# Self-attention softmax handoff between the PE and the Scalar engine split into two head groups

A Trainium2 kernel in raw Bass, reviewed for correctness before it was run.

## The reference

~~~python
import numpy as np
import jax
import jax.numpy as jnp
def _softmax(x, axis=-1):
    return jax.nn.softmax(x, axis=axis)
def _gelu(x):
    return jax.nn.gelu(x, approximate=True)
def _silu(x):
    return jax.nn.silu(x)
def _sigmoid(x):
    return jax.nn.sigmoid(x)
def _layernorm(x, axis=-1, eps=1e-05):
    m = jnp.mean(x, axis=axis, keepdims=True)
    v = jnp.var(x, axis=axis, keepdims=True)
    return (x - m) / jnp.sqrt(v + eps)
def _scatter_add(tgt, idx, src, axis=0):
    return tgt.at[idx].add(src)
def _segment_sum(src, seg, n):
    return jax.ops.segment_sum(src, seg, n)
kernel_name = 'mk_decoder_postln_d1_seqx_r8_7f679b'
def setup_inputs(seed: int=0):
    np.random.seed(seed)
    _w = jnp.asarray
    def _rec_inputs():
        import jax
        import jax.numpy as jnp
        _rk = jax.random.key(seed)
        x = -0.0002928 + 1 * jax.random.normal(jax.random.fold_in(_rk, 1), (16, 64, 256), jnp.float32)
        _lenS = 64 - jax.random.randint(jax.random.fold_in(_rk, 7), (16,), 0, max(1, 64 // 4) + 1, jnp.int32)
        _lenS2 = 64 - jax.random.randint(jax.random.fold_in(_rk, 8), (16,), 0, max(1, 64 // 4) + 1, jnp.int32)
        _ctx_2048P = jax.random.normal(jax.random.fold_in(_rk, 11), (16, 16, 256), jnp.float32)
        _ctx_2048c = jax.random.dirichlet(jax.random.fold_in(_rk, 511), 0.3 * jnp.ones((16,), jnp.float32), (16, 64))
        _ctx_2048t = jnp.einsum('bsk,bkd->bsd', _ctx_2048c, _ctx_2048P)
        _ctx_2048t = _ctx_2048t * jax.lax.rsqrt(jnp.mean(jnp.square(_ctx_2048t)) + 1e-12) * 0.953939
        ctx_2048 = -1.39393e-06 + 0.999914 * (_ctx_2048t + 0.3 * jax.random.normal(jax.random.fold_in(_rk, 611), (16, 64, 256), jnp.float32))
        return (x, ctx_2048)
    x, ctx_2048 = _rec_inputs()
    def _L0_attn_setup():
        import math
        import jax, jax.numpy as jnp
        import numpy as np
        HIDDEN = 256
        HEADS = 16
        HEAD_DIM = HIDDEN // HEADS
        key = jax.random.key(seed)
        kx, kq, kk, kv, ko = jax.random.split(key, 5)
        s = 1.0 / math.sqrt(HIDDEN)
        return {'x': jax.random.normal(kx, (2, 256, HIDDEN), dtype=jnp.float32), 'Wq': jax.random.normal(kq, (HIDDEN, HIDDEN), dtype=jnp.float32) * s, 'Wk': jax.random.normal(kk, (HIDDEN, HIDDEN), dtype=jnp.float32) * s, 'Wv': jax.random.normal(kv, (HIDDEN, HIDDEN), dtype=jnp.float32) * s, 'Wo': jax.random.normal(ko, (HIDDEN, HIDDEN), dtype=jnp.float32) * s}
    _L0_attn_all = _L0_attn_setup()
    _L0_attn_in = {k: v for k, v in _L0_attn_all.items() if k in ('Wq', 'Wk', 'Wv', 'Wo')}
    del _L0_attn_all
    def _L0_xattn_setup():
        import math
        import jax, jax.numpy as jnp
        import numpy as np
        N_HEADS = 8
        CHANNELS = 64
        K_CH = CHANNELS // N_HEADS
        THETA = 10000.0
        def _rope_freqs(length, dim):
            inv_freq = 1.0 / THETA ** (jnp.arange(0, dim, 2, dtype=jnp.float32) / dim)
            f = jnp.arange(length, dtype=jnp.float32)[:, None] * inv_freq[None, :]
            return jnp.concatenate([f, f], axis=-1)
        def _apply_rotary(pos, t):
            half = t.shape[-1] // 2
            rot = jnp.concatenate([-t[..., half:], t[..., :half]], axis=-1)
            return t * jnp.cos(pos) + rot * jnp.sin(pos)
        def _proj(inp, W, b):
            return jnp.einsum('oc,bct->bot', W, inp) + b[None, :, None]
        key = jax.random.key(seed)
        ks = jax.random.split(key, 10)
        B, C, T = (4, CHANNELS, 256)
        bound = math.sqrt(6.0 / (C + C))
        def w(k):
            return jax.random.uniform(k, (C, C), jnp.float32, -bound, bound)
        return {'x': jax.random.normal(ks[0], (B, C, T), jnp.float32), 'c': jax.random.normal(ks[1], (B, C, T), jnp.float32), 'Wq': w(ks[2]), 'bq': jnp.zeros((C,), jnp.float32), 'Wk': w(ks[3]), 'bk': jnp.zeros((C,), jnp.float32), 'Wv': w(ks[4]), 'bv': jnp.zeros((C,), jnp.float32), 'Wo': w(ks[5]), 'bo': jnp.zeros((C,), jnp.float32)}
    _L0_xattn_all = _L0_xattn_setup()
    _L0_xattn_in = {k: v for k, v in _L0_xattn_all.items() if k in ('Wq', 'bq', 'Wk', 'bk', 'Wv', 'bv', 'Wo', 'bo')}
    del _L0_xattn_all
    def _L0_ffn_setup():
        import jax, jax.numpy as jnp
        import numpy as np
        B, S, D = (4, 256, 256)
        E, F, K = (8, 128, 2)
        SF = 128
        EPS = 1e-06
        def _rmsnorm(x, w, eps=EPS):
            var = jnp.mean(x * x, axis=-1, keepdims=True)
            return x * jax.lax.rsqrt(var + eps) * w
        key = jax.random.key(seed)
        ks = jax.random.split(key, 9)
        g = lambda k, shape, scale: jax.random.normal(k, shape, jnp.float32) * scale
        return {'x': g(ks[0], (B, S, D), 1.0), 'rms_weight': jnp.ones((D,), jnp.float32), 'router_w': g(ks[1], (D, E), 0.02), 'w_gate': g(ks[2], (E, D, F), 0.02), 'w_up': g(ks[3], (E, D, F), 0.02), 'w_down': g(ks[4], (E, F, D), 0.02), 'sw_gate': g(ks[5], (D, SF), 0.02), 'sw_up': g(ks[6], (D, SF), 0.02), 'sw_down': g(ks[7], (SF, D), 0.02)}
    _L0_ffn_all = _L0_ffn_setup()
    _L0_ffn_in = {k: v for k, v in _L0_ffn_all.items() if k in ('rms_weight', 'router_w', 'w_gate', 'w_up', 'w_down', 'sw_gate', 'sw_up', 'sw_down')}
    del _L0_ffn_all
    return {'x': x, 'ctx_2048': ctx_2048, 'L0_attn_Wq': _L0_attn_in['Wq'], 'L0_attn_Wk': _L0_attn_in['Wk'], 'L0_attn_Wv': _L0_attn_in['Wv'], 'L0_attn_Wo': _L0_attn_in['Wo'], 'L0_xattn_Wq': _L0_xattn_in['Wq'], 'L0_xattn_bq': _L0_xattn_in['bq'], 'L0_xattn_Wk': _L0_xattn_in['Wk'], 'L0_xattn_bk': _L0_xattn_in['bk'], 'L0_xattn_Wv': _L0_xattn_in['Wv'], 'L0_xattn_bv': _L0_xattn_in['bv'], 'L0_xattn_Wo': _L0_xattn_in['Wo'], 'L0_xattn_bo': _L0_xattn_in['bo'], 'L0_ffn_rms_weight': _L0_ffn_in['rms_weight'], 'L0_ffn_router_w': _L0_ffn_in['router_w'], 'L0_ffn_w_gate': _L0_ffn_in['w_gate'], 'L0_ffn_w_up': _L0_ffn_in['w_up'], 'L0_ffn_w_down': _L0_ffn_in['w_down'], 'L0_ffn_sw_gate': _L0_ffn_in['sw_gate'], 'L0_ffn_sw_up': _L0_ffn_in['sw_up'], 'L0_ffn_sw_down': _L0_ffn_in['sw_down']}
def reference(x, ctx_2048, L0_attn_Wq, L0_attn_Wk, L0_attn_Wv, L0_attn_Wo, L0_xattn_Wq, L0_xattn_bq, L0_xattn_Wk, L0_xattn_bk, L0_xattn_Wv, L0_xattn_bv, L0_xattn_Wo, L0_xattn_bo, L0_ffn_rms_weight, L0_ffn_router_w, L0_ffn_w_gate, L0_ffn_w_up, L0_ffn_w_down, L0_ffn_sw_gate, L0_ffn_sw_up, L0_ffn_sw_down):
    import jax
    import jax.numpy as jnp
    def _L0_attn_ref(x, Wq, Wk, Wv, Wo):
        import math
        import jax, jax.numpy as jnp
        import numpy as np
        HIDDEN = 256
        HEADS = 16
        HEAD_DIM = HIDDEN // HEADS
        B, T, _ = x.shape
        q = x @ Wq.T
        k = x @ Wk.T
        v = x @ Wv.T
        q = q.reshape(B, T, HEADS, HEAD_DIM).transpose(0, 2, 1, 3)
        k = k.reshape(B, T, HEADS, HEAD_DIM).transpose(0, 2, 1, 3)
        v = v.reshape(B, T, HEADS, HEAD_DIM).transpose(0, 2, 1, 3)
        scale = 1.0 / math.sqrt(HEAD_DIM)
        attn = jnp.einsum('bhqd,bhkd->bhqk', q, k) * scale
        attn = jax.nn.softmax(attn, axis=-1)
        out = jnp.einsum('bhqk,bhkd->bhqd', attn, v)
        out = out.transpose(0, 2, 1, 3).reshape(B, T, HIDDEN)
        return out @ Wo.T
    def _L0_xattn_ref(x, c, Wq, bq, Wk, bk, Wv, bv, Wo, bo):
        import math
        import jax, jax.numpy as jnp
        import numpy as np
        N_HEADS = 8
        CHANNELS = 64
        K_CH = CHANNELS // N_HEADS
        THETA = 10000.0
        def _rope_freqs(length, dim):
            inv_freq = 1.0 / THETA ** (jnp.arange(0, dim, 2, dtype=jnp.float32) / dim)
            f = jnp.arange(length, dtype=jnp.float32)[:, None] * inv_freq[None, :]
            return jnp.concatenate([f, f], axis=-1)
        def _apply_rotary(pos, t):
            half = t.shape[-1] // 2
            rot = jnp.concatenate([-t[..., half:], t[..., :half]], axis=-1)
            return t * jnp.cos(pos) + rot * jnp.sin(pos)
        def _proj(inp, W, b):
            return jnp.einsum('oc,bct->bot', W, inp) + b[None, :, None]
        b, _, t_t = x.shape
        t_s = c.shape[2]
        q_emb = _rope_freqs(t_t, K_CH)
        k_emb = _rope_freqs(t_s, K_CH)
        def split_heads(t):
            return t.reshape(b, N_HEADS, K_CH, t.shape[2]).transpose(0, 1, 3, 2)
        q = split_heads(_proj(x, Wq, bq))
        k = split_heads(_proj(c, Wk, bk))
        v = split_heads(_proj(c, Wv, bv))
        q = _apply_rotary(q_emb, q)
        k = _apply_rotary(k_emb, k)
        scores = jnp.einsum('bhtc,bhsc->bhts', q, k) / math.sqrt(K_CH)
        p_attn = jax.nn.softmax(scores, axis=-1)
        out = jnp.einsum('bhts,bhsc->bhtc', p_attn, v)
        out = out.transpose(0, 1, 3, 2).reshape(b, N_HEADS * K_CH, t_t)
        return _proj(out, Wo, bo)
    def _L0_ffn_ref(x, rms_weight, router_w, w_gate, w_up, w_down, sw_gate, sw_up, sw_down):
        import jax, jax.numpy as jnp
        import numpy as np
        B, S, D = (4, 256, 256)
        E, F, K = (8, 128, 2)
        SF = 128
        EPS = 1e-06
        def _rmsnorm(x, w, eps=EPS):
            var = jnp.mean(x * x, axis=-1, keepdims=True)
            return x * jax.lax.rsqrt(var + eps) * w
        b, s, d = x.shape
        e = router_w.shape[1]
        h = _rmsnorm(x, rms_weight)
        ht = h.reshape(-1, d)
        t = ht.shape[0]
        logits = ht @ router_w
        probs = jax.nn.softmax(logits, axis=-1)
        topv, topi = jax.lax.top_k(probs, K)
        topv = topv / jnp.sum(topv, axis=-1, keepdims=True)
        w_dense = jnp.zeros((t, e), ht.dtype).at[jnp.arange(t)[:, None], topi].set(topv)
        g = jnp.einsum('td,edf->tef', ht, w_gate)
        u = jnp.einsum('td,edf->tef', ht, w_up)
        eo = jnp.einsum('tef,efd->ted', jax.nn.silu(g) * u, w_down)
        moe = jnp.einsum('te,ted->td', w_dense, eo)
        sh = jax.nn.silu(ht @ sw_gate) * (ht @ sw_up) @ sw_down
        return (moe + sh).reshape(b, s, d)
    x = _layernorm(x + _L0_attn_ref(x, L0_attn_Wq, L0_attn_Wk, L0_attn_Wv, L0_attn_Wo), axis=-1)
    x = _layernorm(x + _L0_xattn_ref(x, ctx_2048, L0_xattn_Wq, L0_xattn_bq, L0_xattn_Wk, L0_xattn_bk, L0_xattn_Wv, L0_xattn_bv, L0_xattn_Wo, L0_xattn_bo), axis=-1)
    x = _layernorm(x + _L0_ffn_ref(x, L0_ffn_rms_weight, L0_ffn_router_w, L0_ffn_w_gate, L0_ffn_w_up, L0_ffn_w_down, L0_ffn_sw_gate, L0_ffn_sw_up, L0_ffn_sw_down), axis=-1)
    return x
_drawn_inputs = setup_inputs
def setup_inputs(seed=0):
    import zlib
    import numpy as np
    out = dict(_drawn_inputs(seed))
    spreads = {'L0_xattn_bq': (0.0, 0.429),
     'L0_xattn_bk': (0.0, 0.768),
     'L0_xattn_bv': (0.0, 0.8),
     'L0_xattn_bo': (0.0, 0.8),
     'L0_ffn_rms_weight': (1.0, 0.6)}
    factors = {'L0_ffn_router_w': 7.084,
     'L0_ffn_w_gate': 6.242,
     'L0_ffn_w_up': 6.136,
     'L0_ffn_w_down': 6.151,
     'L0_ffn_sw_gate': 4.494,
     'L0_ffn_sw_up': 4.394,
     'L0_ffn_sw_down': 4.429}
    for name, (base, spread) in spreads.items():
        noise = np.random.default_rng([zlib.crc32(name.encode()), seed]).standard_normal(out[name].shape)
        drawn = base * np.exp(spread * noise) if base else spread * noise
        out[name] = jnp.asarray(drawn.astype(out[name].dtype))
    for name, factor in factors.items():
        out[name] = (out[name] * factor).astype(out[name].dtype)
    return out
~~~

## The kernel before

This version passed the check below.

Parts that the change does not touch are left out, as marked.

~~~python
from contextlib import ExitStack
import numpy as np
import concourse.bass as bass
from concourse import mybir
F32 = mybir.dt.float32
F32R = mybir.dt.float32r
ALU = mybir.AluOpType
ACT = mybir.ActivationFunctionType
AX = mybir.AxisListType
P = 128
B, C, D = 16, 64, 256
NTOK = B * C
NPAIR = B // 2
H, HD = 16, 16
XH, XD = 8, 8
NE, F = 8, 128
LN_EPS, RMS_EPS = 1e-5, 1e-6
XROW = 32
MAXROW = 24
CREDIT = 32
def done(n):
    return n + 1 + CREDIT
def free(n, depth):
    return n + 1 + CREDIT - depth
def constant_block():
# ... lines 26 to 33 left out
    blocks["signrow"] = np.broadcast_to(np.where(p % XD < XD // 2, -1.0, 1.0), (P, P))
    blocks["signcol"] = np.where(p % XD < XD // 2, -1.0, 1.0)[:, None]
    blocks["headmask"] = (p[:, None] // HD == np.arange(8)[None, :])
    blocks["fold"] = (p[:, None] % C == np.arange(C)[None, :])
    blocks["sameb"] = (p[:, None] // C == p[None, :] // C)
    blocks["onescol"] = (p % XROW == MAXROW)[:, None]
    sel = np.zeros((P, 2, 2, 2, 2, P))
    for w, parts in enumerate(((0, 0, 1), (0, 1, 0))):
        for b in range(2):
            for h in range(XH):
                for c, part in enumerate(parts):
                    for d in range(XD):
                        sel[64 * b + XD * h + d, w, b, h // 4, part, XROW * (h % 4) + XD * c + d] = 1
    at, cols = {}, 0
    for k, v in blocks.items():
        at[k] = (cols, cols + v.shape[1])
        cols += v.shape[1]
    return np.concatenate([np.asarray(v, np.float32) for v in blocks.values()], axis=1), at, sel.reshape(P, -1).astype(np.float32)
def build(nc, I, out):
    _, CAT, _ = constant_block()
    ncon = max(v[1] for v in CAT.values())
    ctx = ExitStack()
    with ctx:
        def sb(name, shape, dt=F32):
            return ctx.enter_context(nc.sbuf_tensor("b_" + name, shape, dt))
        def sem(name):
            return ctx.enter_context(nc.semaphore(name))
        bank = ctx.enter_context(nc.psum_tensor("bank", [P, 8, 512], F32))
        con = sb("con", [P, ncon])
        K = lambda k: con[:, CAT[k][0]:CAT[k][1]]
        x_sb = sb("x", [P, NPAIR, D])
        sel_r = sb("sel_r", [P, 16, P], F32R)
        sameb_r = sb("sameb_r", [P, P], F32R)
        cx = sb("cx", [P, NPAIR, D])
        xw = sb("xw", [P, 5, P])
        xwo = sb("xwo", [P, 2, C])
        xb = sb("xb", [P, 5])
        bvb = sb("bvb", [P, 4 * C])
        rmsw = sb("rmsw", [P, D])
        rw = sb("rw", [P, 2, P])
        rw_r = sb("rw_r", [P, 2, 2, P], F32R)
        ysum = sb("ysum", [P, 2, D])
        stats = sb("stats", [P, 2, 6])
        mv = sb("mv", [P, 2, 2])
        rstd = sb("rstd", [P, 2])
        wait_here = sb("wait_here", [P, 1])
        half = sb("half", [P, 4])
        kmx = sb("kmx", [P, 4, XH, D], F32R)
        qx = sb("qx", [P, 4, 2, D], F32R)
        kstage = sb("kstage", [P, 2, 2, D], F32R)
        rope = sb("rope", [P, 2, 2, D])
        roped = sb("roped", [P, 2, D])
        hilo = sb("hilo", [P, 2, 2, 2, D], F32R)
        cst = sb("cst", [P, D])
        vst = sb("vst", [P, 2, 2, 2, XH, XROW])
        nmax = sb("nmax", [P, 2, 2, 2, 4])
        mrow = sb("mrow", [4, 2, 2, D], F32R)
        ld_x, ld_w = [sem("ld_x0"), sem("ld_x1")], [sem("ld_wq"), sem("ld_wkv")]
        ld_xn, ld_c, ld_f = sem("ld_xn"), sem("ld_c"), sem("ld_f")
        ld_ctx, ld_f2 = sem("ld_ctx"), sem("ld_f2")
        zeroed = sem("zeroed")
        vbd_zero = sem("vbd_zero")
        consts_ready = sem("consts_ready")
        p0_mm, p0_act, p0_dve = sem("p0_mm"), sem("p0_act"), sem("p0_dve")
        credit = {}
        def dsem(name):
            credit[name] = sem(name)
            return credit[name]
        dve_link, pool_link = sem("dve_link"), sem("pool_link")
        a_st, a_km, a_qm, a_vbd = dsem("a_st"), [dsem("a_km0"), dsem("a_km1")], dsem("a_qm"), dsem("a_vbd")
        a_s1, a_max, a_shift, a_s2, a_pt, a_pv = dsem("a_s1"), dsem("a_max"), dsem("a_shift"), dsem("a_s2"), dsem("a_pt"), dsem("a_pv")
        a_on, a_t, a_ot, a_y = dsem("a_on"), dsem("a_t"), dsem("a_ot"), dsem("a_y")
        bn_done = dsem("bn_done")
        a_var, a_rstd, a_x1, a_sum = dsem("a_var"), dsem("a_rstd"), dsem("a_x1"), dsem("a_sum")
        x_pq, x_pk, x_ropes, x_roped, x_hi, x_lo = (dsem("x_pq"), dsem("x_pk"), dsem("x_ropes"), dsem("x_roped"),
                                                    dsem("x_hi"), dsem("x_lo"))
        x_spread = [dsem("x_spread_q"), dsem("x_spread_k")]
        x_stack = [dsem("x_stack_q"), dsem("x_stack_k")]
        x_cst, x_v, x_vst = dsem("x_cst"), dsem("x_v"), dsem("x_vst")
        x_km = [[sem(f"x_km{s}_{hp}") for hp in range(2)] for s in range(4)]
        x_mrow = [sem(f"x_mrow{s}") for s in range(8)]
        x_s1, x_max, x_mt, x_mte = dsem("x_s1"), dsem("x_max"), dsem("x_mt"), dsem("x_mte")
        x_s2, x_exp, x_pv, x_norm = dsem("x_s2"), dsem("x_exp"), dsem("x_pv"), dsem("x_norm")
        x_n1, x_n2 = dsem("x_n1"), dsem("x_n2")
        x_y, x_ysum, x_var, x_rstd, x_x2 = dsem("x_y"), dsem("x_ysum"), dsem("x_var"), dsem("x_rstd"), dsem("x_x2")
        x_sq, x_rr, x_h, x_ht, x_hhi, x_hlo = dsem("x_sq"), dsem("x_rr"), dsem("x_h"), dsem("x_ht"), dsem("x_hhi"), dsem("x_hlo")
        f_lt, f_lte, f_lg, f_lsub, f_exp, f_w = dsem("f_lt"), dsem("f_lte"), dsem("f_lg"), dsem("f_lsub"), dsem("f_exp"), dsem("f_w")
        f_wtp, f_wT, f_wb = dsem("f_wtp"), dsem("f_wT"), dsem("f_wb")
        f_wrow = [sem("f_wrow0"), sem("f_wrow1")]
        f_whi, f_wlo, f_ahi, f_alo = dsem("f_whi"), dsem("f_wlo"), dsem("f_ahi"), dsem("f_alo")
        f_gu, f_silu, f_prod, f_act, f_dn = [dsem("f_gu0"), dsem("f_gu1")], dsem("f_silu"), dsem("f_prod"), dsem("f_act"), dsem("f_dn")
        f_sum, f_var, f_rstd, f_o, st_out = dsem("f_sum"), dsem("f_var"), dsem("f_rstd"), dsem("f_o"), sem("st_out")
        rw_ready = sem("rw_ready")
        x_consts = sem("x_consts")
        credited = sem("credited")
        scopeA = ctx.enter_context(ExitStack())
        def sbA(name, shape, dt=F32):
            return scopeA.enter_context(nc.sbuf_tensor("a_" + name, shape, dt))
        QT = sbA("QT", [P, 2, NTOK])
        KT = sbA("KT", [P, 2, NTOK])
        V = sbA("V", [P, NPAIR, D])
        wo = sbA("wo", [P, 2, D])
        qst, kst = sbA("qst", [P, 2, 2, P]), sbA("kst", [P, 2, 2, P])
        vbd = sbA("vbd", [P, 2, H, 2, HD + 1])
        negmax = sbA("negmax", [P, 2, H])
        shift = sbA("shift", [P, 2, H, C], F32R)
        pt = sbA("pt", [P, 2, H, C])
        rsum = sbA("rsum", [P, 2, 8, 2])
        on = sbA("on", [P, 2, 2, 8, HD])
        ot = sbA("ot", [P, 2, 2, 2, C])
        scope0 = scopeA.enter_context(ExitStack())
        xT = scope0.enter_context(nc.sbuf_tensor("p_xT", [P, 2, NTOK], F32))
        wqkv = scope0.enter_context(nc.sbuf_tensor("p_wqkv", [P, 3, 2, D], F32))
        sel = scope0.enter_context(nc.sbuf_tensor("p_sel", [P, 16, P], F32))
        scope0.close()
        masked = sbA("masked", [P, 2, 2, 2, 8, P])
        qm, km = [masked[:, 1 - u, 0] for u in range(2)], [masked[:, 1 - u, 1] for u in range(2)]
        scopeA.close()
        hT = sb("hT", [P, 2, 2, NTOK], F32R)
        wgu = sb("wgu", [P, NE + 1, 2, 2, F])
        wdn = sb("wdn", [P, NE + 1, D])
        scopeX = ctx.enter_context(ExitStack())
        def sbX(name, shape, dt=F32):
            return scopeX.enter_context(nc.sbuf_tensor("x_" + name, shape, dt))
        px = sbX("px", [P, 2, 4, 2, D])
        tn = sbX("tn", [P, 2, 16, 32])
        rs = sbX("rs", [P, 2, 16])
        onx = sbX("onx", [P, 4, 2, D])
        sq = sbX("sq", [P, D])
        ms = sbX("ms", [P, 2])
        rr = sbX("rr", [P, 2])
        hx = sbX("hx", [P, 2, D])
        scopeX.close()
        scopeF = ctx.enter_context(ExitStack())
        def sbF(name, shape, dt=F32):
            return scopeF.enter_context(nc.sbuf_tensor("f_" + name, shape, dt))
        kflat = kmx[:].rearrange("p s h k -> p (s h k)")
        WE, WRING = 4 * F + D, 3
        w_r = kflat[:, 0:2 * WRING * WE].rearrange("p (s r n) -> p s r n", s=WRING, r=2)
        act_r = kflat[:, 2 * WRING * WE:2 * WRING * WE + 2048].rearrange("p (s r n) -> p s r n", s=2, r=2)
        sl = sbF("sl", [P, 2, 512])
        act = sbF("act", [P, 2, 512])
        pr = sbF("pr", [P, 2, 512])
# ... lines 177 to 265 left out
        NI = 2 * (NE + 1)
        GU = (3, 5)
        ACC = (2, 7, 1, 0)
# ... lines 269 to 334 left out
        def _(pool):
# ... lines 336 to 354 left out
            def a_step(n, k):
                if valid(k, n, 1, NPAIR):
                    u = (k + 1) % 2
                    pool.wait_ge(a_s2, free(n + 1, 2))
                    for gr in range(2):
                        g.tensor_tensor(qm[u][:, gr],
                                        QT[:, gr, bass.ds((n + 1) * P, P)].rearrange("p (o t) -> p o t", o=1).to_broadcast((P, 8, P)),
                                        K("headmask").rearrange("p (h o) -> p h o", o=1).to_broadcast((P, 8, P)),
                                        ALU.mult).then_inc(a_qm, 1)
                if valid(k, n, -2, NPAIR):
                    u = k % 2
                    pool.wait_ge(a_var, done(n - 2))
                    rstd_of(mv[:, u, 1:2], 1, rstd[:, u:u + 1], 1).then_inc(a_rstd, 1)
                if valid(k, n, 2, NPAIR):
                    u = k % 2
                    pool.wait_ge(a_s1, free(n + 2, 2))
                    if isinstance(n, int) and n == -1:
                        pool.wait_ge(p0_mm, 12)
                    g.tensor_tensor(km[u][:, 1],
                                    KT[:, 1, bass.ds((n + 2) * P, P)].rearrange("p (o t) -> p o t", o=1).to_broadcast((P, 8, P)),
                                    K("headmask").rearrange("p (h o) -> p h o", o=1).to_broadcast((P, 8, P)),
                                    ALU.mult).then_inc(a_km[1], 1)
            a_step.links = 2
            def x_step(m, k):
                if k % 2 and valid(k, m, 3):
                    n = pair_of(m, k, 3)
                    for w in range(2):
                        pool.wait_ge(x_ropes, done(2 * n + w))
                        pool.wait_ge(x_lo, free(2 * n + w, 2))
                        g.tensor_tensor(roped[:, w], rope[:, w, 0], rope[:, w, 1], ALU.add).then_inc(x_roped, 1)
                    for w in range(2):
                        pool.wait_ge(x_hi, done(2 * n + w))
                        g.tensor_tensor(hilo[:, ((k + 3) // 2) % 2, w, 1], roped[:, w], hilo[:, ((k + 3) // 2) % 2, w, 0].bitcast(F32),
                                        ALU.subtract).then_inc(x_lo, 1)
                if k % 2 == 0 and valid(k, m, -4):
                    n = pair_of(m, k, -4)
                    pool.wait_ge(x_var, done(n))
                    rstd_of(mv[:, 0, 1:2], 1, rstd[:, 0:1], 1).then_inc(x_rstd, 1)
                if k % 2 == 0 and valid(k, m, -4):
                    n, u = pair_of(m, k, -4), ((k - 4) // 2) % 2
                    pool.wait_ge(x_sq, done(n))
                    link(g.tensor_tensor(ms[:, u:u + 1], ms[:, u:u + 1], half[:, 3:4], ALU.mult))
                    rstd_of(ms[:, u:u + 1], 2, rr[:, u:u + 1], 1).then_inc(x_rr, 1)
            x_step.links = 2 + 4
            def split_weights(ei):
                pool.wait_ge(f_whi, done(ei))
                e = expert(ei)
                g.tensor_tensor(w_r[:, ei % WRING, 1, 0:4 * F], wgu[:, e].rearrange("p u c f -> p (u c f)"),
                                w_r[:, ei % WRING, 0, 0:4 * F].bitcast(F32), ALU.subtract)
                g.tensor_tensor(w_r[:, ei % WRING, 1, 4 * F:WE], wdn[:, e], w_r[:, ei % WRING, 0, 4 * F:WE].bitcast(F32),
                                ALU.subtract).then_inc(f_wlo, 1)
            a_step(-2, -2)
            def f_weights():
                split_weights(0)
                split_weights(1)
            nothing = lambda: None
            all_steps(pool, link, a_step, x_step, nothing, f_weights, nothing, nothing)
            for ei in range(1, NE + 1):
                e = expert(ei)
                if ei < NE:
                    split_weights(ei + 1)
                pool.wait_ge(f_wrow[e % 2], 16 * (e // 2 + 1))
                pool.wait_ge(f_act, free(2 * e + 3, 4))
                g.partition_broadcast(wb[:, e % 2, :], wrow[0:1, e % 2, :]).then_inc(f_wb, 1)
            for b in range(NPAIR // 2):
                pool.wait_ge(f_var, done(b))
                t = slice(2 * b, 2 * b + 2)
                rstd_of(fmv[:, t, 1], 1, frstd[:, t], 2).then_inc(f_rstd, 1)
        @block.scalar
        def _(sc):
            a = nc.scalar
            def a_step(n, k):
                if valid(k, n, 0, NPAIR):
                    u = k % 2
                    sc.wait_ge(a_pv, free(n, 2))
                    for b in range(2):
                        t = slice(64 * b, 64 * b + 64)
                        last = a.copy(vbd[t, u, :, b, 0:HD], V[t, bass.ds(n, 1), :].rearrange("p o (h d) -> p (o h) d", h=H))
                    last.then_inc(a_vbd, 1)
                    sc.wait_ge(a_s2, done(n))
                    a.activation(pt[:, u].rearrange("p h q -> p (h q)"), bank[:, 2:4, :].rearrange("p a b -> p (a b)"),
                                 ACT.Exp, scale=float(HD) ** -0.5).then_inc(a_pt, 1)
                if valid(k, n, 2, NPAIR):
                    u, tok = k % 2, bass.ds((n + 2) * P, P)
                    sc.wait_ge(a_s2, free(n + 2, 2))
                    a.copy(qst[:, u], QT[:, :, tok]).then_inc(a_st, 1)
                    a.copy(kst[:, u], KT[:, :, tok]).then_inc(a_st, 1)
                if valid(k, n, -1, NPAIR):
                    u = (k - 1) % 2
                    sc.wait_ge(a_t, done(n - 1))
                    sc.wait_ge(a_y, free(n - 1, 2))
                    a.copy(ot[:, u].rearrange("p h b q -> p b h q"),
                           bank[:, 5, 0:256].rearrange("p (b h q) -> p b h q", b=2, h=2)).then_inc(a_ot, 1)
            evac_phase0(sc, lambda o, i: a.copy(o, i), p0_act, 0, 8)
            sc.wait_ge(p0_dve, 4)
            sc.wait_ge(p0_act, 4)
            sc.wait_ge(vbd_zero, 1)
            sc.wait_ge(credited, 1)
            a_step(-2, -2)
            evac_phase0(sc, lambda o, i: a.copy(o, i), p0_act, 8, 12)
            sc.wait_ge(p0_dve, 6)
            sc.wait_ge(p0_act, 6)
            def evac_m(m, k, gr):
                sc.wait_ge(x_mt, done(2 * m + gr))
                wait_mrow_free(sc, m, k, gr)
                a.copy(mrow[:, k % 2, gr, :], bank[0:4, 2, 0:256]).then_inc(x_mte, 1)
            def x_step(m, k):
                for t in range(8):
                    mb, kb, tb = s2_tile(m, k, t)
                    if valid(kb, mb, 0):
                        i = 8 * mb + tb
                        sc.wait_ge(x_s2, done(i))
                        if tb % 4 == 0:
                            sc.wait_ge(x_pv, free(2 * mb + tb // 4, 2))
                        a.activation(px[:, tb // 4, tb % 4].rearrange("p c q -> p (c q)"), bank[:, 5 + t % 2, :], ACT.Exp,
                                     scale=float(XD) ** -0.5).then_inc(x_exp, 1)
                    if t == 1 and valid(k, m, 0):
                        evac_m(m, k, 1)
                    if t == 2 and valid(k, m, 2):
                        sc.wait_ge(x_spread[1], done(m + 2))
                        wait_km_staged(sc, m, k)
                        a.activation(kstage[:, k % 2], bank[:, 1, :].rearrange("p (g q) -> p g q", g=2),
                                     ACT.Identity, bias=K("onescol")).then_inc(x_stack[1], 1)
                    if t == 3 and valid(k, m, 2):
                        sc.wait_ge(x_spread[0], done(m + 2))
                        sc.wait_ge(x_s2, free(8 * (m + 2) + 7, 32))
                        a.copy(qx[:, (k + 2) % 4], bank[:, 0, :].rearrange("p (g q) -> p g q", g=2)).then_inc(x_stack[0], 1)
                    if t == 0 and k % 2 and valid(k, m, 1):
                        n = pair_of(m, k, 1)
                        sc.wait_ge(x_v, free(n, 1))
                        a.copy(cst[:], cx[:, bass.ds(n, 1), :].rearrange("p o d -> p (o d)")).then_inc(x_cst, 1)
                    if t == 7 and k % 2 and valid(k, m, 3):
                        n = pair_of(m, k, 3)
                        for w in range(2):
                            sc.wait_ge(x_roped, done(2 * n + w))
                            sc.wait_ge(x_spread[w], free(2 * n + 1, 4))
                            a.copy(hilo[:, ((k + 3) // 2) % 2, w, 0], roped[:, w]).then_inc(x_hi, 1)
                    if t == 5 and valid(k, m, 1):
                        evac_m(m + 1, k + 1, 0)
                    if t == 5 and k % 2 == 0 and valid(k, m, -4):
                        n, u = pair_of(m, k, -4), ((k - 4) // 2) % 2
                        sc.wait_ge(x_x2, done(n))
                        if not (isinstance(n, int) and n == 0):
                            sc.wait_ge(x_sq, free(n, 1))
                        sc.wait_ge(x_rr, free(n, 2))
                        a.activation(sq[:], x_sb[:, bass.ds(n, 1), :].rearrange("p o d -> p (o d)"), ACT.Square,
                                     accum_out=ms[:, u:u + 1]).then_inc(x_sq, 1)
                    if t == 6 and k % 2 and valid(k, m, -5):
                        n = pair_of(m, k, -5)
                        sc.wait_ge(x_ht, done(n))
                        a.copy(hT[:, 0, :, bass.ds(n * P, P)], bank[:, 0, 0:D].rearrange("p (c t) -> p c t", c=2)).then_inc(x_hhi, 1)
            def split_weights(ei):
                e = expert(ei)
# ... lines 508 to 535 left out
            sc.wait_ge(f_lsub, done(0))
            a.activation(ex[:], lg[:], ACT.Exp).then_inc(f_exp, 1)
            silu_of(1)
            high_part_of(1)
# ... lines 540 to 549 left out
        def _(ve):
            v = nc.vector
            link = Chain(ve, dve_link)
            link(v.memset(vbd[:], 0.0))
            v.memset(vbd[0:64, :, :, 0, HD:HD + 1], 1.0)
            v.memset(vbd[64:128, :, :, 1, HD:HD + 1], 1.0).then_inc(vbd_zero, 1)
            ve.wait_ge(ld_c, 32)
            v.tensor_copy(sel_r[:], sel[:])
# ... lines 558 to 566 left out
            def a_step(n, k):
                if valid(k, n, -1, NPAIR):
                    u = (k - 1) % 2
                    ve.wait_ge(a_pv, done(n - 1))
                    o = bank[:, 4, 0:8 * 2 * (HD + 1)].rearrange("p (h b d) -> p h b d", h=8, b=2)
                    link(v.reciprocal(rsum[:, u], o[:, :, :, HD]))
                    ve.wait_ge(a_t, free(n - 1, 2))
                    for b in range(2):
                        last = v.tensor_tensor(on[:, u, b], o[:, :, b, 0:HD],
                                               rsum[:, u, :, b:b + 1].to_broadcast((P, 8, HD)), ALU.mult)
                    last.then_inc(a_on, 1)
                if valid(k, n, 2, NPAIR):
# ... lines 579 to 591 left out
                if valid(k, n, 1, NPAIR):
# ... lines 593 to 596 left out
                    ve.wait_ge(a_max, done(n + 1))
                    ve.wait_ge(a_s2, free(n + 1, 2))
                    v.tensor_tensor(shift[:, u], K("fold").rearrange("p (o q) -> p o q", o=1).to_broadcast((P, H, C)),
                                    negmax[:, u].rearrange("p (h o) -> p h o", o=1).to_broadcast((P, H, C)),
# ... lines 601 to 695 left out
                else:
                    ve.wait_ge(f_wb, done(e))
                    v.tensor_tensor(act[:, i % 2], pr[:, i % 2], wb[:, e % 2, 512 * hf:512 * hf + 512], ALU.mult).then_inc(f_act, 1)
                ve.wait_ge(f_ahi, done(i))
                v.tensor_tensor(act_r[:, i % 2, 1], act[:, i % 2], act_r[:, i % 2, 0].bitcast(F32), ALU.subtract).then_inc(f_alo, 1)
            item(0)
            ve.wait_ge(f_lg, done(0))
            lps = bank[:, 0, 0:NPAIR * NE].rearrange("p (t e) -> p t e", e=NE)
            link(v.tensor_reduce(lmax[:], lps, AX.X, ALU.max))
            v.tensor_tensor(lg[:], lps, lmax[:].rearrange("p (t o) -> p t o", o=1).to_broadcast((P, NPAIR, NE)),
                            ALU.subtract).then_inc(f_lsub, 1)
            ve.wait_ge(f_lsub, done(0))
            for e in range(NE):
                if e > 0:
                    v.tensor_tensor(ahead[:, :, e, 0:e], lg[:, :, 0:e], lg[:, :, e:e + 1].to_broadcast((P, NPAIR, e)), ALU.is_ge)
                last = v.tensor_tensor(ahead[:, :, e, e:NE], lg[:, :, e:NE], lg[:, :, e:e + 1].to_broadcast((P, NPAIR, NE - e)),
                                       ALU.is_gt)
            link(last)
            link(v.tensor_reduce(rank[:], ahead[:], AX.X, ALU.add))
            ve.wait_ge(f_exp, done(0))
            link(v.scalar_tensor_tensor(wsel[:], rank[:], 2.0, ex[:], ALU.is_lt, ALU.mult))
            link(v.tensor_reduce(wsum[:], wsel[:], AX.X, ALU.add))
            link(v.reciprocal(lmax[:], wsum[:]))
            v.tensor_tensor(wsel[:], wsel[:], lmax[:].rearrange("p (t o) -> p t o", o=1).to_broadcast((P, NPAIR, NE)),
                            ALU.mult).then_inc(f_w, 1)
            for i in range(1, NI):
                item(i)
            def normalise(b):
                ve.wait_ge(f_rstd, done(b))
                for t in (2 * b, 2 * b + 1):
                    v.tensor_scalar(fy[:, t], bank[:, ACC[b], D * (t % 2):D * (t % 2) + D], fmv[:, t, 0:1], frstd[:, t:t + 1],
                                    ALU.subtract, ALU.mult).then_inc(f_o, 1)
            for b in range(NPAIR // 2):
                ve.wait_ge(f_sum, done(b))
                tiles = (2 * b, 2 * b + 1)
                acc = {t: bank[:, ACC[t // 2], D * (t % 2):D * (t % 2) + D] for t in tiles}
                for t in tiles:
                    last = v.bn_stats(fstats[:, t], acc[t])
                link(last)
                for t in tiles:
                    last = v.bn_aggr(fmv[:, t], fstats[:, t])
                last.then_inc(f_var, 1)
                if b > 0:
                    normalise(b - 1)
            normalise(NPAIR // 2 - 1)
        @block.tensor
        def _(pe):
            mm = nc.tensor.matmul
            for n in range(12):
                pe.wait_ge(ld_w[n >= 4], 16)
                pe.wait_ge(ld_x[n % 2], 16)
                if n >= 8:
                    pe.wait_ge((p0_act, p0_dve)[n % 2], (n - 8) // 2 + 1)
                for part in range(1 if n < 8 else 2):
                    for c in range(2):
                        if n < 8:
                            w, gr, hf = n // 4, (n // 2) % 2, n % 2
                            last = mm(bank[:, n, :], wqkv[:, w, c, P * gr:P * gr + P], xT[:, c, 512 * hf:512 * hf + 512],
                                      start=c == 0, stop=c == 1)
                        else:
                            t = 2 * (n - 8) + part
                            last = mm(bank[:, n % 8, D * part:D * part + D], xT[:, c, P * t:P * t + P], wqkv[:, 2, c, :],
                                      start=c == 0, stop=c == 1)
                last.then_inc(p0_mm, 1)
            pe.wait_ge(consts_ready, 1)
            pe.wait_ge(credited, 1)
            pe.wait_ge(ld_xn, 32)
            def a_step(n, k):
                u = k % 2
                if valid(k, n, -1, NPAIR):
                    w = (k - 1) % 2
                    pe.wait_ge(a_pt, done(n - 1))
                    pe.wait_ge(a_vbd, done(n - 1))
                    pe.wait_ge(a_on, free(n - 1, 1))
                    for h in range(H):
                        o = 34 * (h // 2)
                        last = mm(bank[64 * (h % 2):64 * (h % 2) + 64, 4, o:o + 34], pt[:, w, h, :],
                                  vbd[:, w, h].rearrange("p b d -> p (b d)"), start=True, stop=True, skip_group_check=True)
                    last.then_inc(a_pv, 1)
                if isinstance(n, int) and n <= 0:
                    pe.wait_ge(p0_act, 6 + min(n, 0))
                    pe.wait_ge(p0_dve, 6 + min(n, 0))
                if valid(k, n, 1, NPAIR):
                    w = (k + 1) % 2
                    pe.wait_ge(a_st, done(2 * n + 3))
                    pe.wait_ge(a_max, free(n + 1, 1))
                    for gr in range(2):
                        pe.wait_ge(a_km[gr], done(n + 1))
                        for b in range(2):
                            t = slice(64 * b, 64 * b + 64)
                            last = mm(bank[t, gr, :], qst[:, w, gr, t], km[w][:, gr, :, t], start=True, stop=True)
                    last.then_inc(a_s1, 1)
                if valid(k, n, -2, NPAIR):
                    pe.wait_ge(a_ot, done(n - 2))
                    pe.wait_ge(a_sum, free(n - 2, 2))
                    for h2 in range(2):
                        last = mm(bank[:, 6 + u, 0:D], ot[:, u, h2].rearrange("p b q -> p (b q)"), wo[:, h2, :], start=h2 == 0, stop=h2 == 1)
                    last.then_inc(a_y, 1)
                if valid(k, n, 0, NPAIR):
                    pe.wait_ge(a_shift, done(n))
                    pe.wait_ge(a_qm, done(2 * n + 1))
                    pe.wait_ge(a_pt, free(n, 1))
                    for gr in range(2):
                        mm(bank[:, 2 + gr, :], sameb_r[:], shift[:, u, 8 * gr:8 * gr + 8, :], start=True, stop=False, skip_group_check=True)
                        for b in range(2):
                            t = slice(64 * b, 64 * b + 64)
                            last = mm(bank[t, 2 + gr, :], kst[:, u, gr, t], qm[u][:, gr, :, t], start=False, stop=True,
                                      skip_group_check=True)
                    last.then_inc(a_s2, 1)
                if valid(k, n, -1, NPAIR):
                    w = (k - 1) % 2
                    pe.wait_ge(a_on, done(n - 1))
                    pe.wait_ge(a_ot, free(n - 1, 1))
                    for b in range(2):
                        last = nc.tensor.transpose(bank[:, 5, P * b:P * b + P], on[:, w, b].rearrange("p h d -> p (h d)"), K("ident"))
                    last.then_inc(a_t, 1)
            def maxima_rows(m, k, gr):
                pe.wait_ge(x_max, done(8 * m + 4 * gr + 3))
                if gr == 1 and k % 2 == 0:
                    pe.wait_ge(x_vst, done(pair_of(m, k, 0)))
                else:
                    pe.wait_ge(x_mte, free(2 * m + gr, 1))
                for c in range(2):
                    last = nc.tensor.transpose(bank[0:4, 2, P * c:P * c + P], nmax[:, k % 2, gr, c, :], K("ident"))
                last.then_inc(x_mt, 1)
            def weighted_values(m, k, gr, c):
                if c == 0:
                    pe.wait_ge(x_exp, done(8 * m + 4 * gr + 3))
                if gr == 0 and c == 0:
                    pe.wait_ge(x_vst, done(pair_of(m, k, 0)))
                    pe.wait_ge(x_n1, free(m, 1))
                for j in range(4):
                    last = mm(bank[XROW * j:XROW * j + XROW, 7, D * gr:D * gr + D], vst[:, (k // 2) % 2, c, k % 2, 4 * gr + j, :],
                              px[:, gr, j, c, :], start=c == 0, stop=c == 1, skip_group_check=True)
                if c == 1:
                    last.then_inc(x_pv, 1)
            def project(m, k, w, r):
                n = pair_of(m, k, 4)
                if w == 0 and r == 0 and isinstance(m, int) and m < 0:
                    pe.wait_ge(a_x1, done(n))
                if r == 0:
                    pe.wait_ge(x_stack[w], free(2 * n, 2))
                src = (x_sb, cx)[w][:, bass.ds(n, 1), :].rearrange("p o d -> p (o d)")
                mm(bank[:, w, D * r:D * r + D], xw[:, 2 * w + r, :], src, start=True, stop=True,
                   skip_group_check=True).then_inc((x_pq, x_pk)[w], 1)
            def x_step(m, k):
                if isinstance(m, int) and m == -1:
                    pe.wait_ge(a_pt, done(NPAIR - 1))
                    pe.wait_ge(a_on, done(NPAIR - 1))
                for t in range(8):
                    if valid(k, m, 1):
                        m1, s = m + 1, (k + 1) % 4
                        gr, c, hp = t // 4, (t // 2) % 2, t % 2
                        if t == 0:
                            pe.wait_ge(x_stack[0], done(m1))
                        if t < 2:
                            wait_km(pe, m1, k + 1, t)
                        pe.wait_ge(x_max, free(8 * m1 + t, 2))
                        mm(bank[:, 3 + t % 2, :], qx[:, s, gr, P * c:P * c + P],
                           kmx[:, s, 4 * gr + 2 * hp:4 * gr + 2 * hp + 2, :].rearrange("p h k -> p (h k)"),
                           start=True, stop=True).then_inc(x_s1, 1)
                    mb, kb, tb = s2_tile(m, k, t)
                    if valid(kb, mb, 0):
                        s, gr = kb % 4, tb // 4
                        if tb % 4 == 0:
                            wait_mrow(pe, mb, kb, gr)
                        pe.wait_ge(x_exp, free(8 * mb + tb, 2))
                        for c in range(2):
                            last = mm(bank[:, 5 + t % 2, D * c:D * c + D], kmx[:, s, tb, P * c:P * c + P], qx[:, s, gr, :],
                                      start=True, stop=True, skip_group_check=True)
                        last.then_inc(x_s2, 1)
                    if t == 7 and k % 2 and valid(k, m, -3):
                        n = pair_of(m, k, -3)
                        pe.wait_ge(x_norm, done(2 * n + 1))
                        if valid(k, m, 2):
                            pe.wait_ge(x_stack[1], done(m + 2))
                        for gr in range(2):
                            for b in range(2):
                                last = mm(bank[64 * b:64 * b + 64, 1, 0:D], xwo[:, gr, :], onx[:, (k - 3 + b) % 4, gr, :],
                                          start=gr == 0, stop=gr == 1, skip_group_check=True)
# ... lines 876 to 1010 left out
def kernel(**inp):
# ... lines 1012 to 1016 left out
    partner = np.arange(C) ^ (XD // 2)
    evenodd = np.concatenate([np.arange(HD) + HD * h for h in list(range(0, H, 2)) + list(range(1, H, 2))])
    x2d = a["x"].reshape(NTOK, D)
    chunks = lambda w: w.reshape(2, P, -1).transpose(1, 0, 2)
# ... lines 1021 to 1035 left out
    A = {
# ... lines 1037 to 1041 left out
        "xb": np.stack([np.tile(w, 2) for w in (bq, bq[partner], bk, bk[partner], bo)], axis=1),
        "xbv": np.tile(a["L0_xattn_bv"], 4), "rms": a["L0_ffn_rms_weight"],
# ... lines 1044 to 1050 left out
    for name, v in A.items():
        v = np.ascontiguousarray(v)
        arrays["in_" + name] = v
        aps[name] = nc.dram_tensor("in_" + name, v.shape, mybir.dt.from_np(v.dtype), kind="ExternalInput").ap()
    out = nc.dram_tensor("out_y", (NTOK, D), F32, kind="ExternalOutput").ap()
# ... lines 1056 to 1059 left out
~~~

## The change

The exponential of the self-attention scores used to wait for all sixteen heads of a pair, and the weighted-value matmuls used to wait for the whole exponential. The change hands the work over in two halves of eight heads, one PSUM bank each, through the new semaphores `a_s2_first` and `a_pt_first`. The Scalar engine can then take the exponential of bank 2 while the PE still fills bank 3, and the PE can start heads 0 to 7 while heads 8 to 15 are still in the exponential. `a_s2` and `a_pt` keep their old meaning, that the whole pair is finished, so every other wait stays as it is.

~~~diff
--- before.py
+++ after.py
@@ -101,8 +101,9 @@
             return credit[name]
         dve_link, pool_link = sem("dve_link"), sem("pool_link")
         a_st, a_km, a_qm, a_vbd = dsem("a_st"), [dsem("a_km0"), dsem("a_km1")], dsem("a_qm"), dsem("a_vbd")
         a_s1, a_max, a_shift, a_s2, a_pt, a_pv = dsem("a_s1"), dsem("a_max"), dsem("a_shift"), dsem("a_s2"), dsem("a_pt"), dsem("a_pv")
+        a_s2_first, a_pt_first = dsem("a_s2_first"), dsem("a_pt_first")
         a_on, a_t, a_ot, a_y = dsem("a_on"), dsem("a_t"), dsem("a_ot"), dsem("a_y")
         bn_done = dsem("bn_done")
         a_var, a_rstd, a_x1, a_sum = dsem("a_var"), dsem("a_rstd"), dsem("a_x1"), dsem("a_sum")
         x_pq, x_pk, x_ropes, x_roped, x_hi, x_lo = (dsem("x_pq"), dsem("x_pk"), dsem("x_ropes"), dsem("x_roped"),
@@ -430,11 +431,12 @@
                     for b in range(2):
                         t = slice(64 * b, 64 * b + 64)
                         last = a.copy(vbd[t, u, :, b, 0:HD], V[t, bass.ds(n, 1), :].rearrange("p o (h d) -> p (o h) d", h=H))
                     last.then_inc(a_vbd, 1)
-                    sc.wait_ge(a_s2, done(n))
-                    a.activation(pt[:, u].rearrange("p h q -> p (h q)"), bank[:, 2:4, :].rearrange("p a b -> p (a b)"),
-                                 ACT.Exp, scale=float(HD) ** -0.5).then_inc(a_pt, 1)
+                    for gr in range(2):
+                        sc.wait_ge((a_s2_first, a_s2)[gr], done(n))
+                        a.activation(pt[:, u, 8 * gr:8 * gr + 8].rearrange("p h q -> p (h q)"), bank[:, 2 + gr, :],
+                                     ACT.Exp, scale=float(HD) ** -0.5).then_inc((a_pt_first, a_pt)[gr], 1)
                 if valid(k, n, 2, NPAIR):
                     u, tok = k % 2, bass.ds((n + 2) * P, P)
                     sc.wait_ge(a_s2, free(n + 2, 2))
                     a.copy(qst[:, u], QT[:, :, tok]).then_inc(a_st, 1)
@@ -763,12 +765,13 @@
             def a_step(n, k):
                 u = k % 2
                 if valid(k, n, -1, NPAIR):
                     w = (k - 1) % 2
-                    pe.wait_ge(a_pt, done(n - 1))
                     pe.wait_ge(a_vbd, done(n - 1))
                     pe.wait_ge(a_on, free(n - 1, 1))
                     for h in range(H):
+                        if h % 8 == 0:
+                            pe.wait_ge((a_pt_first, a_pt)[h // 8], done(n - 1))
                         o = 34 * (h // 2)
                         last = mm(bank[64 * (h % 2):64 * (h % 2) + 64, 4, o:o + 34], pt[:, w, h, :],
                                   vbd[:, w, h].rearrange("p b d -> p (b d)"), start=True, stop=True, skip_group_check=True)
                     last.then_inc(a_pv, 1)
@@ -800,9 +803,9 @@
                         for b in range(2):
                             t = slice(64 * b, 64 * b + 64)
                             last = mm(bank[t, 2 + gr, :], kst[:, u, gr, t], qm[u][:, gr, :, t], start=False, stop=True,
                                       skip_group_check=True)
-                    last.then_inc(a_s2, 1)
+                        last.then_inc((a_s2_first, a_s2)[gr], 1)
                 if valid(k, n, -1, NPAIR):
                     w = (k - 1) % 2
                     pe.wait_ge(a_on, done(n - 1))
                     pe.wait_ge(a_ot, free(n - 1, 1))
~~~

## The check

The check is the build for the chip, then a run in the instruction-level simulator with its race detector on. The run must end, and the outputs must be finite and agree with the reference within bounds. The ways it can end:

A. it passes
B. a data race: two accesses to the same memory (SBUF, PSUM or DRAM) that nothing orders, a PSUM bank conflict among them
C. a semaphore race: a wait that different increments can meet, or an increment or clear that is not ordered with a wait and can change what the wait sees
D. deadlock or hang: instructions wait on each other for ever, whether the build finds the cycle, the simulator stops, or the run times out
E. NaN or inf turns up in an output or on the way
F. wrong values: finite, but they differ from the reference by more than the check allows
G. a read of memory that was never written or still holds another tile's data, or an access out of bounds
H. the build refuses the kernel: no space, an operand or instruction that the hardware rules do not allow, or a check of the builder such as low-precision accumulation
I. the chip stops the program with an error

## The review, before the run

**Meaning of the old semaphores.** `a_s2` now comes from the last gr=1 matmul, which is the same instruction as before, once per pair. `a_pt` comes from the second activation, which follows the first in the Scalar queue. The code already relies on the last of several same-engine instructions signalling for all of them, as with the two `vbd` copies. So the waits guarding `qm`, `shift` and `qst`, and the x phase entry `pe.wait_ge(a_pt, done(NPAIR - 1))`, still mean that both halves are done.

**Banks 2 and 3.** The PE writes bank `2 + gr` and the Scalar engine reads it.
- The first read waits for `a_s2_first` at `done(n)`, raised by the b=1 matmul of gr=0. The `sameb_r` matmul and the b=0 matmul come earlier in PE order, so bank 2 is complete.
- During that read the PE may write bank 3, a different bank, so there is no PSUM collision.
- The overwrite for pair n waits on `a_pt` at `free(n, 1)` = n+32 = `done(n-1)`. That is the second activation of pair n-1, so both banks have been read.
- During the second exponential the PE may write bank 4, again a different bank.

**`pt`.** The tile is [P, 2, 16, 64]. Slice `8 * gr:8 * gr + 8` flattens to 512 columns, matching `bank[:, 2 + gr, :]`. The scores matmul places `shift[:, u, 8 * gr:8 * gr + 8, :]` in the same bank, so head order is kept. The PE waits for `a_pt_first` at h=0 and `a_pt` at h=8, before reading each half. The Scalar engine writes heads 8 to 15 while the PE reads 0 to 7, and those bytes are disjoint. Slot reuse is still held by `sc.wait_ge(a_pv, free(n, 2))`, ahead of both activations, and `a_pv` still rises only after h=15.

**Work the PE now starts earlier.** Heads 0 to 7 no longer sit behind the full `a_pt` wait.
- They read `vbd`, covered by `a_vbd` at `done(n - 1)`. The Scalar engine waited for `vbd_zero` earlier, so the ones columns are ordered through it.
- They write bank 4, covered by `a_on` at `free(n - 1, 1)`. The phase 0 use of that bank is closed by the `p0_act` and `p0_dve` waits at n ≤ 0.
- Nothing else runs between h=0 and h=8, and after h=8 the PE has the same ordering as before.

**Counts.** Each new semaphore rises once per pair, so it goes from 32 credits to 40 over `NPAIR` = 8. The last wait is `done(7)` = 40. Both are made with `dsem`, so they enter the `credit` dictionary. The code that raises the credits is not shown. If it walks the dictionary they start at 32; if it named semaphores one by one, the first `done(0)` = 33 would hang. That is the place that deserves the least trust, although the dictionary exists for this purpose. Both users wait for `credited` before their first step.

**Semaphore races.** `a_s2_first` has one producer, the PE, and one waiter, the Scalar engine. `a_pt_first` is the reverse. The PE cannot raise the first for n+1 before `a_pt` reaches `done(n)`, so each wait is met by the intended increment.

**Deadlock.** PE step n needs the exponentials of n-1. Those need the scores of n-1, issued in PE step n-1. The Scalar engine in step n needs only scores issued in PE step n. The split adds no edge to later work.

**Build.** The shown code creates about 118 semaphores. The Trainium skill's overview page gives 256 per NeuronCore. The shapes agree, and each gr iteration attaches one increment to its own last matmul.

**Numerics.** Scale, function and inputs of each element are unchanged. The PSUM start and stop flags are unchanged too.

Chances: A 94%, B 2%, C 1%, D 1%, E 0%, F 0.5%, G 0.5%, H 1%, I 0%.

Forecast: A.

## The result

The version passed the check.

## Which parts matter

Each of these was run through the same check:

- the change without its part at lines 434 to 436 (from `sc.wait_ge(a_s2, done(n))`) of the kernel before: deadlocked ("DeadlockException: Deadlock detected! / simulate(): machine quiescent with 44 timeline(s) still parked — deadlock: /   core 0 I-1845: parked on SemWait { wait: SyncWait { sync_type: semaphore, id: 127, ant_name: Some("a_pv"), wait_mode: sem_ge_imm, wait_value: Some(33), wait_reg: None }, receive_overhead_ns: 7 }")
- the change without its part at lines 804 to 804 (from `last.then_inc(a_s2, 1)`) of the kernel before: deadlocked ("DeadlockException: Deadlock detected! / simulate(): machine quiescent with 51 timeline(s) still parked — deadlock: /   core 0 I-1857: parked on SemWait { wait: SyncWait { sync_type: semaphore, id: 127, ant_name: Some("a_pv"), wait_mode: sem_ge_imm, wait_value: Some(33), wait_reg: None }, receive_overhead_ns: 7 }")

## Why

The change splits one handoff into two, and it holds because each half has its own producer signal and consumer wait, while `a_s2` and `a_pt` still mean that the whole pair is done.

**Banks 2 and 3.** The PE finishes bank `2 + gr` with `last.then_inc((a_s2_first, a_s2)[gr], 1)`, and the Scalar engine reads it after `sc.wait_ge((a_s2_first, a_s2)[gr], done(n))`. The next overwrite of either bank waits on `pe.wait_ge(a_pt, free(n, 1))`, which is n+32 = `done(n-1)`. `a_pt` rises on the second activation, so both banks have been read by then. From pair 1 on, the PE has already waited for that value at h=8, earlier in the same step.

**`pt`.** Heads 0 to 7 are read after `a_pt_first`, and heads 8 to 15 after `a_pt`, through `if h % 8 == 0:`. The activation writes `pt[:, u, 8 * gr:8 * gr + 8]`, which is 8 × 64 = 512 columns, one bank. Waiting on `a_pt_first` for both halves would let heads 8 to 15 be read before they are written (not run).

**Counts.** Each new semaphore needs 33 for pair 0 and 40 for pair 7. With one increment per pair, 32 credits must come from elsewhere. The lines that raise them are left out, but the first wait could not be met without them, so the pass shows that `dsem` was enough.

**The runs with a part left out.** Both stop at pair 0, and both print a park on `a_pv` at 33.

Without the Scalar part, the single exponential raises `a_pt` to 33 and nothing raises `a_pt_first`, which stays at 32. In its step n=1 the PE passes the `a_vbd` and `a_on` waits, then parks at h=0 on `a_pt_first` at `done(0)` = 33. That is ahead of the first weighted-value matmul, so `a_pv` stays at 32.

Without the PE's increment line, `a_s2_first` is never raised. The Scalar engine parks in step n=0, ahead of its first exponential. `a_pt_first` is never raised, and the PE parks at the same place in step n=1.

The message does not name the engine parked on `a_pv`. Two shown lines wait for 33: Vector's `ve.wait_ge(a_pv, done(n - 1))` at n=1, and the Scalar engine's `sc.wait_ge(a_pv, free(n, 2))` at n=2. The Scalar engine does not get that far. In the first run it is held in step n=1 on `a_s2` at 34, which the PE raises further down the step where it is parked. In the second it is held in step n=0. So among the shown lines the waiter is Vector, a victim two links from the missing increment in the first run and three in the second.

**Not settled.** These runs show that both new signals must be raised. None moves an increment or wait to a wrong place, leaves out the PE's split wait, or measures whether the overlap saves time.

## On a chip

The pass leaves open whether the finer handoff saves time on a chip; nothing shown measures it. The new overlap puts the PE's writes and the Scalar engine's reads in different PSUM banks, a case that the Trainium skill's page on PSUM reports as running clean on trn2. Letting the last matmul signal for the earlier ones rests on the TensorE page, which says matmuls complete in program order.

## The review in hindsight

The forecast was right. The deciding step was to show that `a_s2` and `a_pt` stay on the last instruction of each pair, so that `free(n, 1)` = `done(n-1)` still frees both banks, and then to find a separate wait for each half of `pt`. Naming the unseen credit code as the weakest place was fair: the shown lines could not close it.

Two small flaws did not touch the outcome. The deadlock paragraph says "The Scalar engine in step n needs only scores issued in PE step n." The same step also waits for `a_pv` at `free(n, 2)`, the weighted values of pair n-2, which the PE issues in step n-1. That edge is unchanged and points backwards, but a full argument has to list it.

The semaphore check set about 118 against 256. The tool message gives `a_pv` id 127, though it is the 28th created in the shown code, so ids do not simply count up from zero and the real headroom was unknown. The accepted build closes that.

## What to carry to other kernels

When one handoff is split in two and the producing engine finishes its pieces in order, keep the old semaphore on the last piece, so that waits that free buffers keep their meaning, and give the first piece its own signal and its own wait. Check that every new wait has an increment on the other engine: with either new signal missing, this kernel deadlocked at its first pair. The semaphore in a deadlock message may belong to a victim, so walk back from it to the first wait that nothing raises.
